# A change to a kernel

A Trainium2 kernel in raw Bass. Each change is traced through the code before it is run; then its result is given, and at the end why.

## The inputs

From the reference program:

~~~python
kernel_name = 'mk_seq_postln_d1_jaxref_r8_d2a7df'
_drawn_inputs = setup_inputs
def setup_inputs(seed: int=0):
    np.random.seed(seed)
    _w = jnp.asarray
    def _L0_attn_setup():
        import jax, jax.numpy as jnp
        import numpy as np
        B, N, DIM = (2, 256, 128)
        H = 16
        HD = DIM // H
        key = jax.random.key(seed)
        ks = jax.random.split(key, 4)
        x = jax.random.normal(ks[0], (B, N, DIM), dtype=jnp.float32)
        w_qkv = jax.random.normal(ks[1], (DIM, 3 * DIM), dtype=jnp.float32) / np.sqrt(DIM)
        w_proj = jax.random.normal(ks[2], (DIM, DIM), dtype=jnp.float32) / np.sqrt(DIM)
        b_proj = jax.random.normal(ks[3], (DIM,), dtype=jnp.float32) * 0.01
        return {'x': x, 'w_qkv': w_qkv, 'w_proj': w_proj, 'b_proj': b_proj}
    _L0_attn_in = _L0_attn_setup()
    def _L0_ffn_setup():
        import jax, jax.numpy as jnp
        import numpy as np
        D_MODEL = 128
        H_SHARED = 256
        H_ROUTED = 128
        N_EXPERTS = 8
        TOP_K = 2
        key = jax.random.key(seed)
        ks = jax.random.split(key, 8)
        B, T = (2, 256)
        sc_d = 1.0 / np.sqrt(D_MODEL)
        sc_hs = 1.0 / np.sqrt(H_SHARED)
        sc_hr = 1.0 / np.sqrt(H_ROUTED)
        return {'x': jax.random.normal(ks[0], (B, T, D_MODEL), dtype=jnp.float32), 'router_w': jax.random.normal(ks[1], (N_EXPERTS, D_MODEL), dtype=jnp.float32) * sc_d, 'router_bias': jnp.zeros((N_EXPERTS,), dtype=jnp.float32), 'sw1': jax.random.normal(ks[2], (D_MODEL, H_SHARED), dtype=jnp.float32) * sc_d, 'sw3': jax.random.normal(ks[3], (D_MODEL, H_SHARED), dtype=jnp.float32) * sc_d, 'sw2': jax.random.normal(ks[4], (H_SHARED, D_MODEL), dtype=jnp.float32) * sc_hs, 'ew1': jax.random.normal(ks[5], (N_EXPERTS, D_MODEL, H_ROUTED), dtype=jnp.float32) * sc_d, 'ew2': jax.random.normal(ks[6], (N_EXPERTS, H_ROUTED, D_MODEL), dtype=jnp.float32) * sc_hr}
    _L0_ffn_in = _L0_ffn_setup()
    _d = {'L0_attn_x': _L0_attn_in['x'], 'L0_attn_w_qkv': _L0_attn_in['w_qkv'], 'L0_attn_w_proj': _L0_attn_in['w_proj'], 'L0_attn_b_proj': _L0_attn_in['b_proj'], 'L0_ffn_router_w': _L0_ffn_in['router_w'], 'L0_ffn_router_bias': _L0_ffn_in['router_bias'], 'L0_ffn_sw1': _L0_ffn_in['sw1'], 'L0_ffn_sw3': _L0_ffn_in['sw3'], 'L0_ffn_sw2': _L0_ffn_in['sw2'], 'L0_ffn_ew1': _L0_ffn_in['ew1'], 'L0_ffn_ew2': _L0_ffn_in['ew2']}
    _x0 = _d['L0_attn_x']
    _d['L0_attn_x'] = jax.random.normal(jax.random.fold_in(jax.random.key(seed), 1), (8, 1024, 128), dtype=_x0.dtype)
    del _x0
    return _d
def setup_inputs(seed=0):
    import zlib
    import numpy as np
    out = dict(_drawn_inputs(seed))
    spreads = {'L0_ffn_router_bias': (0.0, 0.1)}
    factors = {}
    for name, (base, spread) in spreads.items():
        noise = np.random.default_rng([zlib.crc32(name.encode()), seed]).standard_normal(out[name].shape)
        drawn = base * np.exp(spread * noise) if base else spread * noise
        out[name] = jnp.asarray(drawn.astype(out[name].dtype))
    for name, factor in factors.items():
        out[name] = (out[name] * factor).astype(out[name].dtype)
    return out
~~~

## The kernel

This version passes the check below. Parts that the changes do not touch are left out, as marked.

~~~python
from contextlib import ExitStack
import concourse.bass as bass
from concourse import mybir
F32 = mybir.dt.float32
BF16 = mybir.dt.bfloat16
ALU = mybir.AluOpType
ACT = mybir.ActivationFunctionType
AX = mybir.AxisListType
P = 128
PARTS = 6
PAIRS_IN_FLIGHT = 3
EXP_SLOTS = 4
LN_EPS = 1e-5
SAFE = 30.0
def count(it, per, k):
    return it * per + k
def wait(eng, sem, value):
    if isinstance(value, int) and value <= 0:
        return
    eng.wait_ge(sem, value)
def rounds(eng, n, body):
    body(0, True, n == 1)
    if n > 2:
        with eng.Fori(1, n - 1) as it:
            body(it, False, False)
    if n > 1:
        body(n - 1, False, True)
class Chain:
    def __init__(self, eng, sem):
        self.eng, self.sem, self.per, self.lead, self.it, self.k = eng, sem, 0, 0, 0, 0
    def ahead(self):
        self.lead, self.k = self.k, 0
    def begin(self, it, first):
        if not first and not self.per:
            self.per = self.k
        self.it, self.k = it, 0
    def step(self, ins):
        self.k += 1
        ins.then_inc(self.sem, 1)
        self.eng.wait_ge(self.sem, count(self.it, self.per, self.lead + self.k))
def seq_postln_moe_kernel(nc: bass.Bass, xT, x, w_qkv, w_proj, b_proj, router_wT, router_bias,
                          sw1, sw3, sw2, ew1, ew2, out):
    C, T = xT.shape
    N = 1024
    B = T // N
    HEADS = 16
    D = C // HEADS
    E = ew1.shape[0]
    HS = sw1.shape[1]
    SB = HS // P
    NT = N // P
    ROWS = D * PARTS + D
    SHIFT = D * PARTS
    GROUP = 4
    GROUPS = B * HEADS // GROUP
    NC = 512
    CH = N // NC
    scale = float(D) ** -0.5
    ITS = GROUPS // 2
    STEPS = 2 * CH * NT
    CHUNKS = T // NC
    CT = NC // P
    Q_PARTS = (0, 0, 1, 1, 0, 2)
    K_PARTS = (0, 1, 0, 1, 2, 0)
    q_rows = nc.dram_tensor("q_rows", [B * HEADS, ROWS, N], BF16, kind="Internal").ap()
    k_rows = nc.dram_tensor("k_rows", [B * HEADS, SHIFT, N], BF16, kind="Internal").ap()
    with ExitStack() as top:
        def sb(name, shape, dt=F32, ctx=top):
            return ctx.enter_context(nc.sbuf_tensor(name, shape, dt))
        def sem(name, ctx=top):
            return ctx.enter_context(nc.semaphore(name))
        psum = top.enter_context(nc.psum_tensor("psum", [P, 8, NC], F32))
# ... lines 73 to 76 left out
        v_w = sb("v_w", [P, 2, NT, GROUP, 32])
        q_sb = sb("q_sb", [P, 2, 2, N], BF16)
        k_sb = sb("k_sb", [P, 2, 2, N], BF16)
        with ExitStack() as ctx:
            w_sb = sb("w_sb", [C, 3 * C], ctx=ctx)
            x_sb = sb("x_sb", [C, 2, N], ctx=ctx)
            qk = sb("qk", [C, 2, N], ctx=ctx)
            rest = sb("rest", [C, N], ctx=ctx)
            parts = sb("parts", [C, 2, 2, 3, N], BF16, ctx=ctx)
            minus1 = sb("minus1", [D, 2, N], BF16, ctx=ctx)
            m_ones = sem("m_ones", ctx)
            k_ones = sem("k_ones", ctx)
            STORES = 2 * PARTS + 1
            w_in = sem("w_in", ctx)
            x_in = [sem(f"x_in{i}", ctx) for i in range(2)]
            k_abs = sb("k_abs", [C, 1], ctx=ctx)
            bound = sb("bound", [C, 2, N], BF16, ctx=ctx)
            head_of = sb("head_of", [C, HEADS], BF16, ctx=ctx)
            ones_h = sb("ones_h", [HEADS, 1], ctx=ctx)
            b_max = sb("b_max", [HEADS, B], ctx=ctx)
            b_all = sb("b_all", [HEADS, 1], ctx=ctx)
            above = sb("above", [HEADS, 1], ctx=ctx)
            k_abs_out = sem("k_abs_out", ctx)
            bound_out = sem("bound_out", ctx)
# ... lines 101 to 112 left out
            hi_out = sem("hi_out", ctx)
# ... lines 114 to 123 left out
            def _(sp):
                sp.dma_start(w_sb[:], w_qkv).then_inc(w_in, 16)
                def load_x(it, u):
                    wait(sp, v_mm, count(it, 2, u - 1))
                    sp.dma_start(x_sb[:, u], xT[:, bass.ds((it * 2 + u) * N, N)]).then_inc(x_in[u], 16)
                load_x(0, 0)
                sp.wait_ge(m_ones, 1)
                for hh in range(2):
                    for u in range(2):
                        sp.dma_start(k_sb[64 * hh + SHIFT:64 * hh + ROWS, u], minus1[:]).then_inc(k_ones, 16)
                def body(it, first, last):
                    for u in range(2):
                        if not (last and u == 1):
                            load_x(*((it, 1) if u == 0 else (it + 1, 0)))
                        for s, (rows, order) in enumerate(((q_rows, Q_PARTS), (k_rows, K_PARTS))):
                            sp.wait_ge(split, count(it, 4, 2 * u + s + 1))
                            for t, part in enumerate(order):
                                sp.dma_start(rows[bass.ds((it * 2 + u) * HEADS, HEADS), t * D:(t + 1) * D, :],
                                             parts[:, u, s, part]).then_inc(stored[u], 16)
                        sp.wait_ge(bound_out, count(it, 2, u + 1))
                        sp.dma_start(q_rows[bass.ds((it * 2 + u) * HEADS, HEADS), SHIFT:ROWS, :],
                                     bound[:, u]).then_inc(stored[u], 16)
                rounds(sp, B // 2, body)
                sp.wait_ge(k_ones, 64)
                for u in range(2):
                    sp.wait_ge(stored[u], B // 2 * STORES * 16)
            @block.tensor
            def _(pe):
                pe.wait_ge(w_in, 16)
                def body(it, first, last):
                    for u in range(2):
                        pe.wait_ge(x_in[u], count(it, 16, 16))
                        for s in range(2):
                            wait(pe, qk_out, count(it, 4, 2 * u + s - 1))
                            for c in range(CH):
                                mm = pe.matmul(qk_ps[:, s, c * NC:(c + 1) * NC], w_sb[:, s * C:(s + 1) * C],
                                               x_sb[:, u, c * NC:(c + 1) * NC], start=True, stop=True)
                            mm.then_inc(qk_mm, 1)
                        wait(pe, v_out, count(it, 2, u))
                        for t in range(NT):
                            mm = pe.matmul(v_ps[:, t], x_sb[:, u, t * P:(t + 1) * P], w_sb[:, 2 * C:3 * C],
                                           start=True, stop=True)
                        mm.then_inc(v_mm, 1)
                        if not (first and u == 0):
                            bound_sums(it, u - 1)
                    if last:
                        bound_sums(it, 1)
                pe.wait_ge(h_done, 1)
                def bound_sums(it, u):
                    pe.wait_ge(bound_out, count(it, 2, u + 1))
                    wait(pe, bound_max, count(it, 2, u))
                    for c in range(CH):
                        mm = pe.matmul(b_ps[0:HEADS, c * NC:(c + 1) * NC], head_of[:],
                                       bound[:, u % 2, c * NC:(c + 1) * NC], start=True, stop=True)
                    mm.then_inc(bound_mm, 1)
                rounds(pe, B // 2, body)
                pe.wait_ge(above_out, 1)
                pe.matmul(b_ps[0:1, 0:1], ones_h[:], above[:], start=True, stop=True).then_inc(above_mm, 1)
            @block.scalar
            def _(act):
                def body(it, first, last):
                    for u in range(2):
                        for s in range(2):
                            act.wait_ge(qk_mm, count(it, 4, 2 * u + s + 1))
                            wait(act, bound_out, count(it, 2, u))
                            act.activation(qk[:, s], qk_ps[:, s], ACT.Copy,
                                           scale=scale if s == 0 else 1.0).then_inc(qk_out, 1)
                            act.wait_ge(qk_out, count(it, 4, 2 * u + s + 1))
                            if not first:
                                act.wait_ge(stored[u], count(it, STORES * 16, 0))
                            act.activation(parts[:, u, s, 0], qk[:, s], ACT.Copy).then_inc(hi_out, 1)
                        act.wait_ge(k_abs_out, count(it, 2, u + 1))
                        if not first:
                            act.wait_ge(stored[u], count(it, STORES * 16, 0))
                        act.activation(bound[:, u], qk[:, 0], ACT.Abs, scale=k_abs[:]).then_inc(bound_out, 1)
                        act.wait_ge(v_mm, count(it, 2, u + 1))
                        for r in range(2):
                            for h in range(2):
                                ins = act.activation(v_all[:, bass.ds(4 * it + 2 * u + r, 1), h].rearrange(
                                                         "p o t c -> p (o t) c"),
                                                     v_ps[:, :, (2 * r + h) * GROUP * D:(2 * r + h + 1) * GROUP * D],
                                                     ACT.Copy)
                        ins.then_inc(v_out, 1)
                rounds(act, B // 2, body)
            @block.vector
            def _(dve):
                chain = Chain(dve, dve_step)
                def body(it, first, last):
                    chain.begin(it, first)
                    for u in range(2):
                        for s in range(2):
                            hi, mid, lo = (parts[:, u, s, i] for i in range(3))
                            dve.wait_ge(hi_out, count(it, 4, 2 * u + s + 1))
                            chain.step(dve.tensor_tensor(rest[:], qk[:, s], hi, ALU.subtract))
                            chain.step(dve.tensor_copy(mid, rest[:]))
                            dve.tensor_tensor(lo, rest[:], mid, ALU.subtract).then_inc(split, 1)
                            dve.wait_ge(split, count(it, 4, 2 * u + s + 1))
                        dve.tensor_reduce(k_abs[:], qk[:, 1], AX.X, ALU.max,
                                          apply_absolute_value=True).then_inc(k_abs_out, 1)
                        if not (first and u == 0):
                            largest(it, u - 1)
                    if last:
                        largest(it, 1)
                def largest(it, u):
                    dve.wait_ge(bound_mm, count(it, 2, u + 1))
                    dve.tensor_reduce(b_max[:, bass.ds(it * 2 + u, 1)], b_ps[0:HEADS], AX.X,
                                      ALU.max).then_inc(bound_max, 1)
                rounds(dve, B // 2, body)
                dve.wait_ge(bound_max, B)
                dve.tensor_reduce(b_all[:], b_max[:], AX.X, ALU.max).then_inc(b_step, 1)
                dve.wait_ge(b_step, 1)
                dve.tensor_scalar(above[:], b_all[:], SAFE, None, ALU.is_gt).then_inc(above_out, 1)
                dve.wait_ge(above_mm, 1)
                dve.tensor_copy(loose[:], b_ps[0:1, 0:1]).then_inc(loose_out, 1)
            @block.gpsimd
            def _(pool):
                pool.memset(ident[:], 1.0).then_inc(id_one, 1)
                pool.wait_ge(id_one, 1)
                pool.affine_select(out=ident[:], in_=ident[:], compare_op=ALU.is_equal, fill=0.0, base=0,
                                   pattern=[[-1, P]], channel_multiplier=1).then_inc(id_done, 1)
                pool.memset(minus1[:], -1.0).then_inc(m_ones, 1)
                pool.memset(ones_h[:], 1.0).then_inc(h_one, 1)
                pool.memset(head_of[:], 1.0).then_inc(h_one, 1)
                pool.wait_ge(h_one, 2)
                pool.affine_select(out=head_of[:], in_=head_of[:], compare_op=ALU.is_ge, fill=0.0, base=0,
                                   pattern=[[-D, HEADS]], channel_multiplier=1).then_inc(h_one, 1)
                pool.wait_ge(h_one, 3)
                pool.affine_select(out=head_of[:], in_=head_of[:], compare_op=ALU.is_gt, fill=0.0, base=D,
                                   pattern=[[D, HEADS]], channel_multiplier=-1).then_inc(h_done, 1)
# ... lines 253 to 257 left out
        with ExitStack() as ctx:
# ... lines 259 to 269 left out
            TILES = GROUP * NT
# ... lines 271 to 274 left out
            def _(sp):
                def body(it, first, last):
                    for u in range(2):
                        wait(sp, s_mm, count(it, 2 * TILES, (u - 1) * TILES))
                        load_rows(sp, q_rows, SHIFT, q_sb, u, it, qk_in[u])
                        load_rows(sp, k_rows, SHIFT, k_sb, u, it, qk_in[u])
                with sp.If(sp.value_load(loose[:], min_val=0, max_val=HEADS) > 0):
                    rounds(sp, ITS, body)
            @block.tensor
            def _(pe):
                def body(it, first, last):
                    for u in range(2):
                        pe.wait_ge(qk_in[u], count(it, 64, 64))
                        for i in range(TILES):
                            j, t = divmod(i, NT)
                            pair, hh = divmod(j, 2)
                            rows = slice(64 * hh, 64 * hh + SHIFT)
                            wait(pe, s_max, count(it, 2 * TILES, u * TILES + i - 1))
                            for c in range(CH):
                                mm = pe.matmul(s_ps[:, i % 2, c * NC:(c + 1) * NC],
                                               q_sb[rows, u, pair, t * P:(t + 1) * P],
                                               k_sb[rows, u, pair, c * NC:(c + 1) * NC], start=True, stop=True)
                            mm.then_inc(s_mm, 1)
                        pe.wait_ge(s_max, count(it, 2 * TILES, (u + 1) * TILES))
                        wait(pe, m_split, count(it, 2, u))
                        for t in range(NT):
                            mm = pe.transpose(t_ps[0:GROUP, t * P:(t + 1) * P], mx[:, u, t, :], ident[:])
                        mm.then_inc(m_tr, 1)
                with pe.If(pe.value_load(loose[:], min_val=0, max_val=HEADS) > 0):
                    rounds(pe, ITS, body)
            @block.vector
            def _(dve):
                chain = Chain(dve, m_step)
                def body(it, first, last):
                    chain.begin(it, first)
                    for u in range(2):
                        for i in range(TILES):
                            j, t = divmod(i, NT)
                            dve.wait_ge(s_mm, count(it, 2 * TILES, u * TILES + i + 1))
                            dve.tensor_reduce(mx[:, u, t, j:j + 1], s_ps[:, i % 2], AX.X,
                                              ALU.max).then_inc(s_max, 1)
                        dve.wait_ge(m_tr, count(it, 2, u + 1))
                        wait(dve, m_store, count(it, 32, 16 * u))
                        chain.step(dve.tensor_copy(shift[:, 0], t_ps[0:GROUP]))
                        chain.step(dve.tensor_tensor(mxT[:, 0], t_ps[0:GROUP], shift[:, 0], ALU.subtract))
                        chain.step(dve.tensor_copy(shift[:, 1], mxT[:, 0]))
                        chain.step(dve.tensor_tensor(mxT[:, 1], mxT[:, 0], shift[:, 1], ALU.subtract))
                        dve.tensor_copy(shift[:, 2], mxT[:, 1]).then_inc(m_split, 1)
                with dve.If(dve.value_load(loose[:], min_val=0, max_val=HEADS) > 0):
                    dve.memset(shift[:], 0.0).then_inc(m_zero, 1)
                    dve.wait_ge(m_zero, 1)
                    rounds(dve, ITS, body)
            @block.gpsimd
            def _(pool):
                def body(it, first, last):
                    for u in range(2):
                        pool.wait_ge(m_split, count(it, 2, u + 1))
                        pool.dma_start(q_rows[bass.ds((it * 2 + u) * GROUP, GROUP), SHIFT:ROWS, :],
                                       shift[:]).then_inc(m_store, 16)
                with pool.If(pool.value_load(loose[:], min_val=0, max_val=HEADS) > 0):
                    rounds(pool, ITS, body)
                    pool.wait_ge(m_store, GROUPS * 16)
        with ExitStack() as ctx:
# ... lines 338 to 352 left out
            PAIRS = 2 * STEPS
            OCH = 2 * CH
# ... lines 355 to 359 left out
            def _(sp):
                def body(it, first, last):
                    for u in range(2):
                        wait(sp, scores, count(it, PAIRS, (u + 1) * PAIRS // 2 - PAIRS))
                        load_rows(sp, q_rows, ROWS, q_sb, u, it, rows_in[u])
                        load_rows(sp, k_rows, SHIFT, k_sb, u, it, rows_in[u])
                rounds(sp, ITS, body)
            @block.gpsimd
            def _(pool):
                pool.memset(v_w[:], 0.0).then_inc(v_zero, 1)
                pool.wait_ge(v_zero, 1)
                pool.memset(v_w[:, :, :, :, D:D + 1], 1.0).then_inc(v_zero, 1)
                def body(it, first, last):
                    for u in range(2):
                        wait(pool, pv, count(it, STEPS, (u + 1) * STEPS // 2 - STEPS))
                        src = v_all[:, bass.ds(it, 1), u].rearrange("p o t (j d) -> p (o t) j d", j=GROUP)
                        pool.tensor_copy(v_w[:, u, :, :, 0:D], src).then_inc(v_ready, 1)
                rounds(pool, ITS, body)
            @block.tensor
            def _(pe):
                pe.wait_ge(v_zero, 2)
                def score_pair(it, p):
# ... lines 382 to 385 left out
                    if c == 0 and t == 0 and pair == 0:
                        pe.wait_ge(rows_in[u], count(it + nxt, 64, 64))
                    wait(pe, exps, count(it, PAIRS, last_user(p) + 1))
                    for hh in range(2):
                        rows = slice(64 * hh, 64 * hh + ROWS)
# ... lines 391 to 393 left out
                def weigh(it, s):
# ... lines 395 to 398 left out
                    if t == 0:
                        wait(pe, o_norm, count(it, OCH, o - 1))
                    pe.wait_ge(exps, count(it, PAIRS, 2 * s + 2))
                    for j in range(GROUP):
# ... lines 403 to 411 left out
                for p in range(PAIRS_IN_FLIGHT):
                    score_pair(0, p)
                def body(it, first, last):
                    for s in range(STEPS):
                        for p in (2 * s + PAIRS_IN_FLIGHT, 2 * s + PAIRS_IN_FLIGHT + 1):
                            if not (last and p >= PAIRS):
                                score_pair(it, p)
                        weigh(it, s)
                        if s % NT == 1 and not (first and s < NT):
                            turn(it, s // NT - 1)
                    if last:
                        turn(it, OCH - 1)
                rounds(pe, ITS, body)
            @block.scalar
            def _(act):
                def body(it, first, last):
                    for p in range(PAIRS):
                        s, pair = divmod(p, 2)
                        act.wait_ge(scores, count(it, PAIRS, p + 1))
                        if pair == 0:
                            wait(act, pv, count(it, STEPS, s - EXP_SLOTS + 1))
                        act.activation(p_sb[:, s % EXP_SLOTS, 2 * pair:2 * pair + 2, :],
                                       psum[:, 2 * slot(p):2 * slot(p) + 2, :], ACT.Exp).then_inc(exps, 1)
                rounds(act, ITS, body)
            @block.vector
            def _(dve):
                def body(it, first, last):
                    for o in range(OCH):
                        dve.wait_ge(pv, count(it, STEPS, NT * (o + 1)))
                        dve.tensor_copy(o_sb[:, o % 2], psum[:, 6 + o % 2]).then_inc(o_out, 1)
                        dve.wait_ge(o_tr, count(it, OCH, o + 1))
                        turned = psum[:, 6 + o % 2, :].rearrange("p (t j r) -> p t j r", t=CT, j=GROUP)
                        dve.reciprocal(r_sb[:], turned[:, :, :, D]).then_inc(recip, 1)
                        dve.wait_ge(recip, count(it, OCH, o + 1))
                        dst = attn_all[:, bass.ds(it, 1), o // CH, o % CH].rearrange(
                            "p o t (j d) -> p (o t) j d", j=GROUP)
                        dve.tensor_tensor(dst, turned[:, :, :, 0:D],
                                          r_sb[:].unsqueeze(3).broadcast_to([P, CT, GROUP, D]),
                                          ALU.mult).then_inc(o_norm, 1)
                rounds(dve, ITS, body)
        mixed_tail(nc, top, psum, attn_all, ident, x, w_proj, b_proj, router_wT, router_bias,
                   sw1, sw3, sw2, ew1, ew2, out)
def mixed_tail(nc, top, psum, attn_all, ident, x, w_proj, b_proj, router_wT, router_bias,
               sw1, sw3, sw2, ew1, ew2, out):
    T, C = x.shape
    E, _, H = ew1.shape
    SB = sw1.shape[1] // P
    NC = 512
    CT = NC // P
    CHUNKS = T // NC
    CH = 2
    QUARTERS = attn_all.shape[1] * 2 * CH // CHUNKS
    UPS = 2 * SB + E
    DOWNS = 1 + E
    H_BANKS = (2, 3, 4)
    Y_BANKS = (5, 6, 7)
    with ExitStack() as ctx:
        def sb(name, shape, dt=F32):
            return ctx.enter_context(nc.sbuf_tensor(name, shape, dt))
        def sem(name):
            return ctx.enter_context(nc.semaphore(name))
        wp = sb("wp", [C, C])
        rw = sb("rw", [C, E])
        s1 = sb("s1", [C, SB * P])
        s3 = sb("s3", [C, SB * P])
        s2 = sb("s2", [P, SB, C])
        e1 = sb("e1", [C, E, H])
# ... lines 479 to 481 left out
        before = sb("before", [P, E, E])
# ... lines 483 to 486 left out
        x1 = sb("x1", [P, 2, CT, C])
        x1T = sb("x1T", [C, 2, NC])
        st = sb("st", [P, CT, 6])
# ... lines 490 to 505 left out
        half = sb("half", [P, CT])
        comb = sb("comb", [P, CT, E])
        sig = sb("sig", [P, 2, NC])
        silu = sb("silu", [P, 2, NC])
        gated = sb("gated", [P, SB, NC])
        act_h = sb("act_h", [H, 3, NC])
        acc = sb("acc", [P, CT, C])
        o_t = sb("o_t", [P, 2, CT, C])
        w_in = sem("tw_in")
        consts = sem("consts")
        x_in = [sem(f"tx_in{i}") for i in range(2)]
        x_biased = sem("x_biased")
        a_ready = sem("a_ready")
# ... lines 519 to 536 left out
        added = sem("added")
        dve_step = sem("t_step")
        pool_step = sem("p_step")
        normed = sem("normed")
        stored = [sem(f"t_stored{i}") for i in range(2)]
        WEIGHTS = 9
        block = ctx.enter_context(nc.Block())
        ROUNDS = CHUNKS // CH
        def banks(i):
            return psum[:, i].rearrange("p (t c) -> p t c", t=CT)
        @block.sync
        def _(sp):
            def load_x(it, u):
                wait(sp, u_ready, count(it, CH, u - 1))
                sp.dma_start(x_t[:, u], x[bass.ds((it * CH + u) * NC, NC), :].rearrange(
                    "(t p) c -> p t c", p=P)).then_inc(x_in[u], 16)
            for dst, src in ((wp, w_proj), (rw, router_wT), (s1, sw1), (s3, sw3),
                             (s2, sw2.rearrange("(s h) c -> h s c", h=P)),
                             (e1, ew1.rearrange("e c h -> c e h")), (e2, ew2.rearrange("e h c -> h e c")),
                             (pbias, b_proj), (rbias, router_bias)):
                sp.dma_start(dst[:], src).then_inc(w_in, 16)
            def body(it, first, last):
                for u in range(CH):
                    load_x(it, u)
                    if not (first and u == 0):
                        v = (u - 1) % CH
                        done = it * CH + u - 1
                        sp.wait_ge(normed, count(it, CH, u))
                        sp.dma_start(out[bass.ds(done * NC, NC), :].rearrange("(t p) c -> p t c", p=P),
                                     o_t[:, v]).then_inc(stored[v], 16)
            rounds(sp, ROUNDS, body)
            sp.wait_ge(normed, CHUNKS)
            sp.dma_start(out[(CHUNKS - 1) * NC:, :].rearrange("(t p) c -> p t c", p=P),
                         o_t[:, CH - 1]).then_inc(stored[CH - 1], 16)
            for v in range(CH):
                sp.wait_ge(stored[v], ROUNDS * 16)
        @block.gpsimd
        def _(pool):
            pool.memset(neg_half[:], -0.5).then_inc(consts, 1)
            pool.memset(before[:], 1.0).then_inc(consts, 1)
            pool.wait_ge(consts, 2)
            pool.affine_select(out=before[:], in_=before[:], compare_op=ALU.is_gt, fill=0.0, base=0,
                               pattern=[[1, E], [-1, E]], channel_multiplier=0).then_inc(consts, 1)
            pool.wait_ge(w_in, 16 * WEIGHTS)
            pool.wait_ge(consts, 3)
            def front(it, u):
                wait(pool, a_tr, count(it, CH, u - 1))
                for g in range(QUARTERS):
                    src = attn_all[:, bass.ds(it * 2 + g // 2, 1), g % 2, u].rearrange("p o t c -> p (o t) c")
                    ins = pool.tensor_copy(a_t[:, u, :, g * (C // QUARTERS):(g + 1) * (C // QUARTERS)], src)
                ins.then_inc(a_ready, 1)
                pool.wait_ge(x_in[u], count(it, 16, 16))
                pool.tensor_tensor(x_t[:, u], x_t[:, u], pbias[:].unsqueeze(1).broadcast_to([P, CT, C]),
                                   ALU.add).then_inc(x_biased, 1)
                power(it, u, 0)
            def power(it, u, which):
                pool.wait_ge(var_in[which], count(it, CH, u + 1))
                pool.tensor_tensor(rstd[:], ve[:], neg_half[:], ALU.pow).then_inc(std_out[which], 1)
            front(0, 0)
            def body(it, first, last):
                for u in range(CH):
                    if not (last and u == CH - 1):
                        front(*((it, u + 1) if u + 1 < CH else (it + 1, 0)))
                    power(it, u, 1)
            rounds(pool, ROUNDS, body)
        @block.tensor
        def _(pe):
            pe.wait_ge(w_in, 16 * WEIGHTS)
            def front_attn(it, u):
                pe.wait_ge(a_ready, count(it, CH, u + 1))
                wait(pe, x1T_out, count(it, CH, u))
                for t in range(CT):
                    mm = pe.transpose(psum[:, 0, t * P:(t + 1) * P], a_t[:, u, t, :], ident[:])
                mm.then_inc(a_tr, 1)
            def front_proj(it, u):
                pe.wait_ge(a_out, count(it, CH, u + 1))
                wait(pe, sig_out, count(it, CH, u))
                for t in range(CT):
                    mm = pe.matmul(psum[:, 1, t * P:(t + 1) * P], aT[:, t * P:(t + 1) * P], wp[:],
# ... lines 616 to 622 left out
            def front_router(it, u):
# ... lines 624 to 627 left out
                mm.then_inc(logits, 1)
            def rise(it, u, n, weights):
                wait(pe, *up_free(it, u, n - 3))
                pe.matmul(psum[:, H_BANKS[n % 3]], weights, x1T[:, u], start=True, stop=True).then_inc(up, 1)
            def up_free(it, u, n):
# ... lines 633 to 636 left out
                return gelu_out, count(it, CH * E, E * u + n - 2 * SB + 1)
            def fall(it, u, n):
                wait(pe, added, count(it, CH * DOWNS, DOWNS * u + n - 2))
                if n == 0:
                    pe.wait_ge(gated_out, count(it, CH * SB, SB * (u + 1)))
                else:
                    pe.wait_ge(gelu_out, count(it, CH * E, E * u + n))
                y = banks(Y_BANKS[n % 3])
                for t in range(CT):
                    tok = slice(t * P, (t + 1) * P)
                    if n:
                        mm = pe.matmul(y[:, t], act_h[:, (n - 1) % 3, tok], e2[:, n - 1], start=True, stop=True)
                    else:
                        for s in range(SB):
                            mm = pe.matmul(y[:, t], gated[:, s, tok], s2[:, s], start=(s == 0), stop=(s == SB - 1))
                mm.then_inc(down, 1)
            for stage in (front_attn, front_proj, front_turn, front_router):
                stage(0, 0)
            def body(it, first, last):
                for u in range(CH):
                    ahead = (it, u + 1) if u + 1 < CH else (it + 1, 0)
                    front = [] if last and u == CH - 1 else [front_attn, front_proj, front_turn, front_router]
                    def next_front():
                        if front:
                            front.pop(0)(*ahead)
                    for s in range(SB):
                        rise(it, u, 2 * s, s1[:, s * P:(s + 1) * P])
                        rise(it, u, 2 * s + 1, s3[:, s * P:(s + 1) * P])
                        if s == 0:
                            next_front()
                    rise(it, u, 2 * SB, e1[:, 0])
                    next_front()
                    rise(it, u, 2 * SB + 1, e1[:, 1])
                    fall(it, u, 0)
                    for e in range(2, E + 2):
                        if e < E:
                            rise(it, u, 2 * SB + e, e1[:, e])
                        fall(it, u, e - 1)
                        if e in (E // 2, E // 2 + 2):
                            next_front()
            rounds(pe, ROUNDS, body)
        @block.scalar
        def _(act):
            def take_attn(it, u):
                act.wait_ge(a_tr, count(it, CH, u + 1))
                wait(act, proj, count(it, CH, u))
                act.activation(aT[:], psum[:, 0], ACT.Copy).then_inc(a_out, 1)
            def take_x1T(it, u):
                act.wait_ge(x1_tr, count(it, CH, u + 1))
                wait(act, up, count(it, CH * UPS, UPS * (u - 1)))
                act.activation(x1T[:, u], psum[:, 0], ACT.Copy).then_inc(x1T_out, 1)
            def route(it, u):
                act.wait_ge(logits, count(it, CH, u + 1))
                wait(act, comb_out, count(it, CH, u - 1))
                act.activation(sg[:, u], psum[:, 1, 0:CT * E].rearrange("p (t e) -> p t e", e=E),
                               ACT.Sigmoid).then_inc(sig_out, 1)
            take_attn(0, 0)
            take_x1T(0, 0)
            def body(it, first, last):
                for u in range(CH):
                    ahead = (it, u + 1) if u + 1 < CH else (it + 1, 0)
                    more = not (last and u == CH - 1)
                    route(it, u)
                    for s in range(SB):
                        act.wait_ge(up, count(it, CH * UPS, UPS * u + 2 * s + 1))
                        wait(act, silu_out, count(it, CH * SB, SB * u + s - 1))
                        act.activation(sig[:, s % 2], psum[:, H_BANKS[2 * s % 3]], ACT.Sigmoid).then_inc(sig_h, 1)
                    for e in range(E):
                        if e == 0 and more:
                            take_attn(*ahead)
                        if e == E // 2 + 1 and more:
                            take_x1T(*ahead)
                        act.wait_ge(up, count(it, CH * UPS, UPS * u + 2 * SB + e + 1))
                        user = e - 3 if e >= 3 else max(range(e, E, 3)) - E - 1
                        wait(act, down, count(it, CH * DOWNS, DOWNS * u + user + 2))
                        act.activation(act_h[:, e % 3], psum[:, H_BANKS[(2 * SB + e) % 3]],
                                       ACT.Gelu).then_inc(gelu_out, 1)
            rounds(act, ROUNDS, body)
        @block.vector
        def _(dve):
            dve.wait_ge(w_in, 16 * WEIGHTS)
            dve.wait_ge(consts, 3)
            chain = Chain(dve, dve_step)
            def norm(it, u, which, src, dst, done):
                for t in range(CT):
                    ins = dve.bn_stats(st[:, t], src[:, t])
                chain.step(ins)
                (mean_e, var_e), (mean_o, var_o) = ((st[:, :, 3 * i + 1], st[:, :, 3 * i + 2]) for i in range(2))
                dve.tensor_tensor(mean[:], mean_e, mean_o, ALU.add)
                dve.tensor_tensor(apart[:], mean_e, mean_o, ALU.subtract)
                chain.step(dve.tensor_tensor(ve[:], var_e, var_o, ALU.add))
                dve.tensor_scalar(mean[:], mean[:], 0.5, None, ALU.mult)
                dve.tensor_scalar(ve[:], ve[:], 1.0 / C, LN_EPS, ALU.mult, ALU.add)
                chain.step(dve.scalar_tensor_tensor(out=apart[:], in0=apart[:], scalar=0.25, in1=apart[:],
                                                    op0=ALU.mult, op1=ALU.mult))
                dve.tensor_tensor(ve[:], ve[:], apart[:], ALU.add).then_inc(var_in[which], 1)
                dve.wait_ge(std_out[which], count(it, CH, u + 1))
                for t in range(CT):
                    ins = dve.tensor_scalar(dst[:, t], src[:, t], mean[:, t:t + 1], rstd[:, t:t + 1],
                                            ALU.subtract, ALU.mult)
                ins.then_inc(done, 1)
            def front_norm(it, u):
                dve.wait_ge(proj, count(it, CH, u + 1))
                dve.wait_ge(x_biased, count(it, CH, u + 1))
                dve.tensor_tensor(u1[:], banks(1), x_t[:, u], ALU.add).then_inc(u_ready, 1)
                dve.wait_ge(u_ready, count(it, CH, u + 1))
                norm(it, u, 0, u1, x1[:, u], x1_ready)
            def gates(it, u):
# ... lines 745 to 763 left out
                chain.step(dve.tensor_tensor(rden[:], rden[:], okd[:], ALU.mult))
                chain.step(dve.tensor_tensor(sm[:], sm[:], rden[:].unsqueeze(2).broadcast_to([P, CT, E]), ALU.mult))
                dve.tensor_tensor(comb[:], sm[:], hm[:], ALU.add).then_inc(comb_out, 1)
                dve.wait_ge(comb_out, count(it, CH, u + 1))
            def add_expert(it, u, n):
                dve.wait_ge(down, count(it, CH * DOWNS, DOWNS * u + n + 1))
                y = banks(Y_BANKS[n % 3])
                if n == 0:
                    dve.tensor_tensor(acc[:], y, x1[:, u], ALU.add).then_inc(added, 1)
                else:
                    for t in range(CT):
                        ins = dve.scalar_tensor_tensor(out=acc[:, t], in0=y[:, t], scalar=comb[:, t, n - 1:n],
                                                       in1=acc[:, t], op0=ALU.mult, op1=ALU.add)
                    ins.then_inc(added, 1)
                dve.wait_ge(added, count(it, CH * DOWNS, DOWNS * u + n + 1))
            front_norm(0, 0)
            chain.ahead()
            def body(it, first, last):
                chain.begin(it, first)
                for u in range(CH):
                    ahead = (it, u + 1) if u + 1 < CH else (it + 1, 0)
                    more = not (last and u == CH - 1)
                    for s in range(SB):
                        dve.wait_ge(sig_h, count(it, CH * SB, SB * u + s + 1))
                        dve.tensor_tensor(silu[:, s % 2], psum[:, H_BANKS[2 * s % 3]], sig[:, s % 2],
                                          ALU.mult).then_inc(silu_out, 1)
                        dve.wait_ge(silu_out, count(it, CH * SB, SB * u + s + 1))
                        dve.wait_ge(up, count(it, CH * UPS, UPS * u + 2 * s + 2))
                        wait(dve, down, count(it, CH * DOWNS, DOWNS * (u - 1) + 1))
                        dve.tensor_tensor(gated[:, s], psum[:, H_BANKS[(2 * s + 1) % 3]], silu[:, s % 2],
                                          ALU.mult).then_inc(gated_out, 1)
                    gates(it, u)
                    add_expert(it, u, 0)
                    if more:
                        front_norm(*ahead)
                    for n in range(1, DOWNS):
                        add_expert(it, u, n)
                    if not first:
                        dve.wait_ge(stored[u], count(it, 16, 0))
                    norm(it, u, 1, acc, o_t[:, u], normed)
            rounds(dve, ROUNDS, body)
def kernel(L0_attn_x, L0_attn_w_qkv, L0_attn_w_proj, L0_attn_b_proj, L0_ffn_router_w, L0_ffn_router_bias,
           L0_ffn_sw1, L0_ffn_sw3, L0_ffn_sw2, L0_ffn_ew1, L0_ffn_ew2):
    import numpy as np
    import concourse.bacc as bacc
    from concourse.bass_utils import run_bass_kernel_spmd
    x = np.asarray(L0_attn_x)
    b, n, c = x.shape
    x = np.ascontiguousarray(x.reshape(b * n, c))
    rows = np.zeros((P, 1), np.float32).shape[0]
    arrays = {
        "xT": np.ascontiguousarray(x.T), "x": x, "w_qkv": np.asarray(L0_attn_w_qkv),
        "w_proj": np.asarray(L0_attn_w_proj),
        "b_proj": np.ascontiguousarray(np.broadcast_to(np.asarray(L0_attn_b_proj), (rows, c))),
        "router_wT": np.ascontiguousarray(np.asarray(L0_ffn_router_w).T),
        "router_bias": np.ascontiguousarray(
            np.broadcast_to(np.asarray(L0_ffn_router_bias), (rows, L0_ffn_router_bias.shape[0]))),
        "sw1": np.asarray(L0_ffn_sw1), "sw3": np.asarray(L0_ffn_sw3), "sw2": np.asarray(L0_ffn_sw2),
        "ew1": np.asarray(L0_ffn_ew1), "ew2": np.asarray(L0_ffn_ew2),
    }
    nc = bacc.Bacc("TRN2", target_bir_lowering=False, num_devices=1)
    args = [nc.dram_tensor(f"in_{k}", a.shape, mybir.dt.from_np(a.dtype), kind="ExternalInput").ap()
            for k, a in arrays.items()]
    out = nc.dram_tensor("result", x.shape, F32, kind="ExternalOutput").ap()
    seq_postln_moe_kernel(nc, *args, out)
    r = run_bass_kernel_spmd(nc, [{f"in_{k}": a for k, a in arrays.items()}], core_ids=[0])
    return r.results[0]["result"].reshape(b, n, c)
~~~

## The check

Each version is built for the chip and then run in the instruction-level simulator with its race detector on. The run must end, and the outputs must be finite and agree with the reference within bounds. A version can fail by a data race, a semaphore race, a deadlock, NaN or inf, wrong values, a read of memory that it has not written, or a refusal by the build. The simulator fills memory that was never written with NaN and refuses most reads of bytes that still belong to an earlier tile.

## Change 1, to the kernel above

~~~diff
--- before.py
+++ after.py
@@ -80,7 +80,7 @@
         with ExitStack() as ctx:
             w_sb = sb("w_sb", [C, 3 * C], ctx=ctx)
             x_sb = sb("x_sb", [C, 2, N], ctx=ctx)
-            qk = sb("qk", [C, 2, N], ctx=ctx)
+            qk = sb("qk", [C, 2, 2, N], ctx=ctx)
             rest = sb("rest", [C, N], ctx=ctx)
             parts = sb("parts", [C, 2, 2, 3, N], BF16, ctx=ctx)
             minus1 = sb("minus1", [D, 2, N], BF16, ctx=ctx)
@@ -89,7 +89,7 @@
             STORES = 2 * PARTS + 1
             w_in = sem("w_in", ctx)
             x_in = [sem(f"x_in{i}", ctx) for i in range(2)]
-            k_abs = sb("k_abs", [C, 1], ctx=ctx)
+            k_abs = sb("k_abs", [C, 2], ctx=ctx)
             bound = sb("bound", [C, 2, N], BF16, ctx=ctx)
             head_of = sb("head_of", [C, HEADS], BF16, ctx=ctx)
             ones_h = sb("ones_h", [HEADS, 1], ctx=ctx)
@@ -185,17 +185,13 @@
                     for u in range(2):
                         for s in range(2):
                             act.wait_ge(qk_mm, count(it, 4, 2 * u + s + 1))
-                            wait(act, bound_out, count(it, 2, u))
-                            act.activation(qk[:, s], qk_ps[:, s], ACT.Copy,
+                            wait(act, bound_out, count(it, 2, u - 1))
+                            act.activation(qk[:, u, s], qk_ps[:, s], ACT.Copy,
                                            scale=scale if s == 0 else 1.0).then_inc(qk_out, 1)
                             act.wait_ge(qk_out, count(it, 4, 2 * u + s + 1))
                             if not first:
                                 act.wait_ge(stored[u], count(it, STORES * 16, 0))
-                            act.activation(parts[:, u, s, 0], qk[:, s], ACT.Copy).then_inc(hi_out, 1)
-                        act.wait_ge(k_abs_out, count(it, 2, u + 1))
-                        if not first:
-                            act.wait_ge(stored[u], count(it, STORES * 16, 0))
-                        act.activation(bound[:, u], qk[:, 0], ACT.Abs, scale=k_abs[:]).then_inc(bound_out, 1)
+                            act.activation(parts[:, u, s, 0], qk[:, u, s], ACT.Copy).then_inc(hi_out, 1)
                         act.wait_ge(v_mm, count(it, 2, u + 1))
                         for r in range(2):
                             for h in range(2):
@@ -204,6 +200,11 @@
                                                      v_ps[:, :, (2 * r + h) * GROUP * D:(2 * r + h + 1) * GROUP * D],
                                                      ACT.Copy)
                         ins.then_inc(v_out, 1)
+                        act.wait_ge(k_abs_out, count(it, 2, u + 1))
+                        if not first:
+                            act.wait_ge(stored[u], count(it, STORES * 16, 0))
+                        act.activation(bound[:, u], qk[:, u, 0], ACT.Abs, scale=k_abs[:, u:u + 1]).then_inc(
+                            bound_out, 1)
                 rounds(act, B // 2, body)
             @block.vector
             def _(dve):
@@ -214,11 +215,11 @@
                         for s in range(2):
                             hi, mid, lo = (parts[:, u, s, i] for i in range(3))
                             dve.wait_ge(hi_out, count(it, 4, 2 * u + s + 1))
-                            chain.step(dve.tensor_tensor(rest[:], qk[:, s], hi, ALU.subtract))
+                            chain.step(dve.tensor_tensor(rest[:], qk[:, u, s], hi, ALU.subtract))
                             chain.step(dve.tensor_copy(mid, rest[:]))
                             dve.tensor_tensor(lo, rest[:], mid, ALU.subtract).then_inc(split, 1)
                             dve.wait_ge(split, count(it, 4, 2 * u + s + 1))
-                        dve.tensor_reduce(k_abs[:], qk[:, 1], AX.X, ALU.max,
+                        dve.tensor_reduce(k_abs[:, u:u + 1], qk[:, u, 1], AX.X, ALU.max,
                                           apply_absolute_value=True).then_inc(k_abs_out, 1)
                         if not (first and u == 0):
                             largest(it, u - 1)
@@ -463,6 +464,7 @@
     QUARTERS = attn_all.shape[1] * 2 * CH // CHUNKS
     UPS = 2 * SB + E
     DOWNS = 1 + E
+    LAG = 2 * SB + 1
     H_BANKS = (2, 3, 4)
     Y_BANKS = (5, 6, 7)
     with ExitStack() as ctx:
@@ -509,7 +511,7 @@
         silu = sb("silu", [P, 2, NC])
         gated = sb("gated", [P, SB, NC])
         act_h = sb("act_h", [H, 3, NC])
-        acc = sb("acc", [P, CT, C])
+        acc = sb("acc", [P, 2, CT, C])
         o_t = sb("o_t", [P, 2, CT, C])
         w_in = sem("tw_in")
         consts = sem("consts")
@@ -555,9 +557,11 @@
                              (e1, ew1.rearrange("e c h -> c e h")), (e2, ew2.rearrange("e h c -> h e c")),
                              (pbias, b_proj), (rbias, router_bias)):
                 sp.dma_start(dst[:], src).then_inc(w_in, 16)
+            load_x(0, 0)
             def body(it, first, last):
                 for u in range(CH):
-                    load_x(it, u)
+                    if not (last and u == CH - 1):
+                        load_x(*((it, u + 1) if u + 1 < CH else (it + 1, 0)))
                     if not (first and u == 0):
                         v = (u - 1) % CH
                         done = it * CH + u - 1
@@ -588,17 +592,23 @@
                 pool.wait_ge(x_in[u], count(it, 16, 16))
                 pool.tensor_tensor(x_t[:, u], x_t[:, u], pbias[:].unsqueeze(1).broadcast_to([P, CT, C]),
                                    ALU.add).then_inc(x_biased, 1)
-                power(it, u, 0)
             def power(it, u, which):
                 pool.wait_ge(var_in[which], count(it, CH, u + 1))
                 pool.tensor_tensor(rstd[:], ve[:], neg_half[:], ALU.pow).then_inc(std_out[which], 1)
             front(0, 0)
+            power(0, 0, 0)
             def body(it, first, last):
                 for u in range(CH):
-                    if not (last and u == CH - 1):
-                        front(*((it, u + 1) if u + 1 < CH else (it + 1, 0)))
-                    power(it, u, 1)
+                    ahead = (it, u + 1) if u + 1 < CH else (it + 1, 0)
+                    more = not (last and u == CH - 1)
+                    if more:
+                        front(*ahead)
+                    if not (first and u == 0):
+                        power(it, u - 1, 1)
+                    if more:
+                        power(*ahead, 0)
             rounds(pool, ROUNDS, body)
+            power(ROUNDS - 1, CH - 1, 1)
         @block.tensor
         def _(pe):
             pe.wait_ge(w_in, 16 * WEIGHTS)
@@ -659,21 +669,20 @@
                     def next_front():
                         if front:
                             front.pop(0)(*ahead)
-                    for s in range(SB):
-                        rise(it, u, 2 * s, s1[:, s * P:(s + 1) * P])
-                        rise(it, u, 2 * s + 1, s3[:, s * P:(s + 1) * P])
-                        if s == 0:
+                    for n in range(UPS):
+                        if n < 2 * SB:
+                            rise(it, u, n, (s3 if n % 2 else s1)[:, n // 2 * P:(n // 2 + 1) * P])
+                        else:
+                            rise(it, u, n, e1[:, n - 2 * SB])
+                        if n in (1, 2 * SB, UPS - 4, UPS - 2):
                             next_front()
-                    rise(it, u, 2 * SB, e1[:, 0])
-                    next_front()
-                    rise(it, u, 2 * SB + 1, e1[:, 1])
-                    fall(it, u, 0)
-                    for e in range(2, E + 2):
-                        if e < E:
-                            rise(it, u, 2 * SB + e, e1[:, e])
-                        fall(it, u, e - 1)
-                        if e in (E // 2, E // 2 + 2):
-                            next_front()
+                        if n >= LAG:
+                            fall(it, u, n - LAG)
+                        elif n < DOWNS + LAG - UPS and not (first and u == 0):
+                            fall(it, u - 1, n + UPS - LAG)
+                if last:
+                    for n in range(UPS - LAG, DOWNS):
+                        fall(it, CH - 1, n)
             rounds(pe, ROUNDS, body)
         @block.scalar
         def _(act):
@@ -767,15 +776,19 @@
                 dve.wait_ge(comb_out, count(it, CH, u + 1))
             def add_expert(it, u, n):
                 dve.wait_ge(down, count(it, CH * DOWNS, DOWNS * u + n + 1))
-                y = banks(Y_BANKS[n % 3])
+                y, v = banks(Y_BANKS[n % 3]), u % CH
                 if n == 0:
-                    dve.tensor_tensor(acc[:], y, x1[:, u], ALU.add).then_inc(added, 1)
+                    dve.tensor_tensor(acc[:, v], y, x1[:, v], ALU.add).then_inc(added, 1)
                 else:
                     for t in range(CT):
-                        ins = dve.scalar_tensor_tensor(out=acc[:, t], in0=y[:, t], scalar=comb[:, t, n - 1:n],
-                                                       in1=acc[:, t], op0=ALU.mult, op1=ALU.add)
+                        ins = dve.scalar_tensor_tensor(out=acc[:, v, t], in0=y[:, t], scalar=comb[:, t, n - 1:n],
+                                                       in1=acc[:, v, t], op0=ALU.mult, op1=ALU.add)
                     ins.then_inc(added, 1)
                 dve.wait_ge(added, count(it, CH * DOWNS, DOWNS * u + n + 1))
+            def last_norm(it, u):
+                v = u % CH
+                wait(dve, stored[v], count(it + (u - v) // CH, 16, 0))
+                norm(it, u, 1, acc[:, v], o_t[:, v], normed)
             front_norm(0, 0)
             chain.ahead()
             def body(it, first, last):
@@ -783,6 +796,10 @@
                 for u in range(CH):
                     ahead = (it, u + 1) if u + 1 < CH else (it + 1, 0)
                     more = not (last and u == CH - 1)
+                    begun = not (first and u == 0)
+                    if begun:
+                        for n in range(UPS - LAG, DOWNS):
+                            add_expert(it, u - 1, n)
                     for s in range(SB):
                         dve.wait_ge(sig_h, count(it, CH * SB, SB * u + s + 1))
                         dve.tensor_tensor(silu[:, s % 2], psum[:, H_BANKS[2 * s % 3]], sig[:, s % 2],
@@ -792,15 +809,18 @@
                         wait(dve, down, count(it, CH * DOWNS, DOWNS * (u - 1) + 1))
                         dve.tensor_tensor(gated[:, s], psum[:, H_BANKS[(2 * s + 1) % 3]], silu[:, s % 2],
                                           ALU.mult).then_inc(gated_out, 1)
+                    if begun:
+                        last_norm(it, u - 1)
                     gates(it, u)
                     add_expert(it, u, 0)
                     if more:
                         front_norm(*ahead)
-                    for n in range(1, DOWNS):
+                    for n in range(1, UPS - LAG):
                         add_expert(it, u, n)
-                    if not first:
-                        dve.wait_ge(stored[u], count(it, 16, 0))
-                    norm(it, u, 1, acc, o_t[:, u], normed)
+                if last:
+                    for n in range(UPS - LAG, DOWNS):
+                        add_expert(it, CH - 1, n)
+                    last_norm(it, CH - 1)
             rounds(dve, ROUNDS, body)
 def kernel(L0_attn_x, L0_attn_w_qkv, L0_attn_w_proj, L0_attn_b_proj, L0_ffn_router_w, L0_ffn_router_bias,
            L0_ffn_sw1, L0_ffn_sw3, L0_ffn_sw2, L0_ffn_ew1, L0_ffn_ew2):
~~~

### Trace

1. The hunks in order.
 - `qk` becomes `[C, 2, 2, N]` (slot u) and `k_abs` becomes `[C, 2]`.
 - The scalar queue of the first stage waits `bound_out` one lower and moves the `bound` activation behind the `v_all` copies. The vector queue indexes `qk[:, u, s]` and `k_abs[:, u:u + 1]`.
 - Tail: `LAG = 2 * SB + 1`, and `acc` gets two slots.
 - Sync preloads x chunk 0 and then loads one chunk ahead.
 - Gpsimd takes `power` out of `front` and delays `power(..., 1)` by a chunk.
 - Tensor: one loop over `UPS`, with `fall` lagging by `LAG` and crossing the chunk border.
 - Vector: `add_expert` gets slot `v`; new `last_norm`; the late adds and the closing norm of chunk k-1 move into the body of chunk k; the tail is flushed under `if last`.

2. Constants: T = 8192, B = 8, SB = 2, E = 8, CHUNKS = 16, CH = 2, ROUNDS = 8, UPS = 12, DOWNS = 9, LAG = 5, UPS - LAG = 7. Below, k is the chunk number 2*it + u.

3. First stage, `qk` reuse. For chunk k, `wait(act, bound_out, count(it, 2, u - 1))` demands k-1 increments, so bounds 0..k-2 are done, and chunk k-2 is the last user of slot u. The vector reads of that slot (the subtraction and `k_abs`) precede `k_abs_out` of k-2, which bound k-2 awaited. The slot is free.

4. First stage, `bound` and `k_abs` reuse. Could scalar overwrite `bound[:, u]` while `bound_sums` of k-2 reads it? That sum is issued in tensor's pass k-1, ahead of the `qk_mm` increments of k. Matmuls complete in program order, as the Trainium skill's TensorE page says, so `qk_mm` of k covers it. The store side has `stored[u]`. `k_abs[:, u]` is rewritten after `hi_out` of k, which scalar issues behind bound k-2 and behind a wait on a completed qk copy. The `[C, 1]` column as `scale` is a legal pointer operand.

5. First stage, a cycle from moving `bound` after the `v_mm` wait? Tensor does qk(k), v(k) needing `v_out` >= k, then bound_sums(k-1) needing `bound_out` >= k. Scalar has both for chunk k-1 before chunk k starts. Sync loads k+1 after `v_mm` >= k and only then waits for splits and bound. No cycle. `qk` adds 8 KiB per partition and the printed buffers sum far below the limit.

6. Tail, tensor order for k. Rise 0, fall(k-1, 7), rise 1, front_attn(k+1), fall(k-1, 8), rises 2 to 4, front_proj(k+1), then rise 5 with fall 0, up to rise 11 with fall 6. front_turn stands at n = 8 and front_router at n = 10. For the last chunk, falls 7 and 8 follow. Each fall 0..8 occurs once. With u-1 = -1 in a middle pass, `added` is `18*it - 9 + 7 - 2`, 14 at it = 1, which is right.

7. `act_h` slots. Gelu e = 0 of k waits `down` >= 9k-1, that is fall(k-1, 7), the reader of expert 6 in slot 0. e = 1 waits 9k, fall 8. Both falls are issued at n = 0 and 1, ahead of rises 4 and 5. For e >= 3, fall e-2 is issued at n = e+3, ahead of rise e+4. Neither a race nor a cycle. The end of `up_free` is partly left out; the rise sequence itself is unchanged.

8. Vector against tensor. Body k does add(k-1, 7), add(k-1, 8), the gates' products, last_norm(k-1), `gates`, add(k, 0), front_norm(k+1), adds 1..6. front_turn at n = 8 needs front_norm(k+1), which needs fall(k, 0) from n = 5 and proj from n = 4. Both are earlier. Fall 2 at n = 7 needs `added` >= 9k, given by add(k-1, 8). Inner lines of `gates`, `front_turn` and `front_router` are left out.

9. Gpsimd and sync. Gpsimd: front(k+1), power(k-1, 1), power(k+1, 0), which matches vector's last_norm(k-1), front_norm(k+1). The final power(7, 1, 1) matches the flush. Front(k+1) needs load k+1, which sync issues before it waits `normed` >= k. `rstd` and `ve` therefore alternate in step.

10. `last_norm` and `stored`. For u = -1, v = 1 and (u - v)//CH = -1, giving 16*(it-1): the stores of slot 1 through chunk (it-2, 1). For u = 0 it is 16*it on slot 0. Flush: 112 on slot 1. All correct. `acc[:, v]` is written by `n == 0` before its other uses.

11. The chain counter remains. `begin` takes the period from the first body: `if not first and not self.per: self.per = self.k`. It presumes every body but the last takes as many steps as the first. Does that still hold? `norm` holds three `chain.step` calls; let g be those of `gates`. `front_norm(0, 0)` then `chain.ahead()` gives lead = 3.
 - Before the change, each chunk of the first body took g + 3 + 3, total 2g+12, same as a middle body.
 - Now the first body at u = 0 has `begun` False: g + 3. At u = 1: 3 + g + 3. Total 2g+9.
 - A middle body has `begun` True twice: 3 + g + 3 twice, total 2g+12.
 So per = 2g+9 although the loop increments `t_step` 2g+12 times a trip. Whatever g is, the difference is three.

12. Values by trip. At it = 1, the count before is 3 + (2g+9) = 2g+12; the first step makes 2g+13 and waits for (2g+9) + 3 + 1 = 2g+13. Exact. At it = 2, the count before is 2g+12 + 2g+12 = 4g+24; the first step will make 4g+25 but waits for 2(2g+9) + 4 = 4g+22, already reached. The deficit is 3(it-1): 3 at it = 2, 15 at it = 6, 18 at it = 7. `rounds` runs it = 1..6 in the loop, so it = 2 is reached.

13. Consequence. In `last_norm` at it = 2, `chain.step(ins)` on the last `bn_stats` no longer waits for that instruction, and the next `dve.tensor_tensor(mean[:], mean_e, mean_o, ALU.add)` reads `st`. The same goes for `mean`/`ve` into their `tensor_scalar`. Does queue order on vector cover it? The Trainium skill's VectorE page says the pipeline flush does not make a same-engine read-after-write safe, and a semaphore is needed. No other wait lies between those two instructions. The accesses are unordered.

14. Is it a semaphore race instead? All increments of `t_step` come from one queue in order, and the wait is merely too low, so the fault shows on the data in `st`. Nothing hangs, since low waits always pass.

15. Forecast: the schedule, slots and the other counters hold. The chain period is three short from the third trip of the tail, on every schedule, which leaves read-after-write pairs on vector unordered. Wrong values could follow but the race detector should meet the race first.

Verdict before the run: it fails with a data race (chance of passing: 3 in 100).

### Result

The version failed with a data race.

~~~text
RaceCondition: Single-core race (core 0)
READ(st) without proper synchronization with prior op WRITE(st) which is DVE instruction #605, but this READ is only synchronized with DVE instructions through #603.
Prior Instruction I-6264 : DVE BNStats wait:S[t_stored1]>=R[DVE_tmp_6261] out=[dt.float32@st_set:[[24, 128], [1, 6]]] in=[dt.float32@acc_set+512:[[1024, 128], [1, 128]]] 
Current Instruction I-6273 : DVE TensorTensor wait:S[t_step]>=R[DVE_tmp_6270] out=[dt.float32@mean_set:[[4, 128], [1, 4]]] in=[dt.float32@st_set+1:[[24, 128], [6, 4]], dt.float32@st_set+4:[[24, 128], [6, 4]]] op=AluOpType.add 
~~~

## Trying a fix

Steps 11 to 13 found it: I-6264 (#605) is the `bn_stats` of `last_norm(it, -1)`, slot 1; `t_step` is awaited too low, so I-6273 has order only through #603. Counting `front_norm(0, 0)` into body zero restores period 2g+12, lead zero; padding steps would be artificial.

~~~diff
--- before.py
+++ after.py
@@ -791,7 +791,7 @@
                 norm(it, u, 1, acc[:, v], o_t[:, v], normed)
             front_norm(0, 0)
-            chain.ahead()
             def body(it, first, last):
-                chain.begin(it, first)
+                if not first:
+                    chain.begin(it, first)
                 for u in range(CH):
                     ahead = (it, u + 1) if u + 1 < CH else (it + 1, 0)
~~~

The opening norm's three steps plus 2g+9 give a period of 2g+12, equal to a middle body, so step k of trip `it` waits for exactly it*(2g+12)+k. The last body may differ, since nothing follows it. No buffer or semaphore is added. The remaining risk is a fault in the new schedule that the early stop hid, most likely at left-out lines such as the end of `up_free` or the inside of `gates`. Chance of passing: 88 in 100.

The patched version passed the check.

The run confirms that the data race on `st` is gone and the outputs agree; the patched version was not run on a chip. The patch cures the fault: each `t_step` wait again names its own instruction. It gives up no overlap and no part of the change, and only leaves `Chain.ahead` unused. The other two `Chain` users take equal steps in every body, so no further place needs mending. The forecast's doubt about left-out lines did not materialise.

## Why change 1 failed

The rule comes from the code. `Chain.step` waits for `count(self.it, self.per, self.lead + self.k)`, and `begin` freezes `self.per` at the first body's step count, so the count taken there must equal the steps of each looped body; the last body's own count does not matter, since no trip follows it. Before the change both took 2g+12 steps.

A chip could be harmed too: the Trainium skill's VectorE page measures stale same-engine reads without a semaphore, and the add reads the last `bn_stats` output directly behind it. Not run on a chip.

The trace in hindsight. The forecast was right. Steps 11 and 12 decided it, and both hold. Step 13 named the dependence of the message, `st` into the `mean` add; the message cites the t = 0 `bn_stats` of the same unordered group. Step 14 rightly kept it a data race. Step 11 left g open because `gates` is partly left out, which does not matter, since g cancels in the difference of three. Step 8 rested on unseen lines of `gates`, `front_turn` and `front_router`. The patched version keeps the schedule, slots and cross-engine counts that steps 3 to 10 cleared, so their doubts are settled in the simulator. No second fault showed.

To carry over. When work is software-pipelined across a loop border and a helper learns its per-trip semaphore count from the peeled first body, compare the count that the helper takes as its period with the steps of a middle body. Steps issued before the first body may belong to that count, as in the patch. Then compare the wait with the true count at the second looped trip, since the first looped trip can still match.
